# Second-layer self-attention: value projection delayed by one group, and the loading and splitting of the value, output and BitLinear weights rescheduled

A Trainium2 kernel in raw Bass, reviewed for correctness before it was run.

## The reference

~~~python
import numpy as np
import jax
import jax.numpy as jnp
def _softmax(x, axis=-1):
    return jax.nn.softmax(x, axis=axis)
def _gelu(x):
    return jax.nn.gelu(x, approximate=True)
def _silu(x):
    return jax.nn.silu(x)
def _sigmoid(x):
    return jax.nn.sigmoid(x)
def _layernorm(x, axis=-1, eps=1e-05):
    m = jnp.mean(x, axis=axis, keepdims=True)
    v = jnp.var(x, axis=axis, keepdims=True)
    return (x - m) / jnp.sqrt(v + eps)
def _scatter_add(tgt, idx, src, axis=0):
    return tgt.at[idx].add(src)
def _segment_sum(src, seg, n):
    return jax.ops.segment_sum(src, seg, n)
kernel_name = 'mk_perceiver_d2_seqx_r4_b11586'
def setup_inputs(seed: int=0):
    np.random.seed(seed)
    _w = jnp.asarray
    def _rec_inputs():
        import jax
        import jax.numpy as jnp
        _rk = jax.random.key(seed)
        x = -0.0002928 + 1 * jax.random.normal(jax.random.fold_in(_rk, 1), (128, 32, 256), jnp.float32)
        _lenS = 32 - jax.random.randint(jax.random.fold_in(_rk, 7), (128,), 0, max(1, 32 // 4) + 1, jnp.int32)
        _lenS2 = 257 - jax.random.randint(jax.random.fold_in(_rk, 8), (128,), 0, max(1, 257 // 4) + 1, jnp.int32)
        _ctx_1024P = jax.random.normal(jax.random.fold_in(_rk, 11), (128, 16, 256), jnp.float32)
        _ctx_1024c = jax.random.dirichlet(jax.random.fold_in(_rk, 511), 0.3 * jnp.ones((16,), jnp.float32), (128, 257))
        _ctx_1024t = jnp.einsum('bsk,bkd->bsd', _ctx_1024c, _ctx_1024P)
        _ctx_1024t = _ctx_1024t * jax.lax.rsqrt(jnp.mean(jnp.square(_ctx_1024t)) + 1e-12) * 0.953939
        ctx_1024 = -1.39393e-06 + 0.999914 * (_ctx_1024t + 0.3 * jax.random.normal(jax.random.fold_in(_rk, 611), (128, 257, 256), jnp.float32))
        return (x, ctx_1024)
    x, ctx_1024 = _rec_inputs()
    def _L0_xattn_setup():
        import jax, jax.numpy as jnp
        import numpy as np
        DIM = 256
        NUM_HEADS = 16
        HEAD_DIM = DIM // NUM_HEADS
        key = jax.random.key(seed)
        ks = jax.random.split(key, 11)
        B, N, C = (2, 512, DIM)
        s = 1.0 / np.sqrt(C)
        inp = {'q': jax.random.normal(ks[0], (B, N, C), jnp.float32), 'k': jax.random.normal(ks[1], (B, N, C), jnp.float32), 'v': jax.random.normal(ks[2], (B, N, C), jnp.float32), 'Wq': jax.random.normal(ks[3], (C, C), jnp.float32) * s, 'bq': jnp.zeros((C,), jnp.float32), 'Wk': jax.random.normal(ks[4], (C, C), jnp.float32) * s, 'bk': jnp.zeros((C,), jnp.float32), 'Wv': jax.random.normal(ks[5], (C, C), jnp.float32) * s, 'bv': jnp.zeros((C,), jnp.float32), 'Wo': jax.random.normal(ks[6], (C, C), jnp.float32) * s, 'bo': jnp.zeros((C,), jnp.float32)}
        return inp
    _L0_xattn_all = _L0_xattn_setup()
    _L0_xattn_in = {k: v for k, v in _L0_xattn_all.items() if k in ('Wq', 'bq', 'Wk', 'bk', 'Wv', 'bv', 'Wo', 'bo')}
    del _L0_xattn_all
    def _L0_attn_setup():
        import jax, jax.numpy as jnp
        import numpy as np
        B, T, E, H = (2, 512, 256, 16)
        HD = E // H
        def _xavier(key, shape):
            limit = float(np.sqrt(6.0 / (shape[0] + shape[1])))
            return jax.random.uniform(key, shape, dtype=jnp.float32, minval=-limit, maxval=limit)
        key = jax.random.key(seed)
        kx, kq, kk, kv = jax.random.split(key, 4)
        return {'x': jax.random.normal(kx, (B, T, E), dtype=jnp.float32), 'w_Q': _xavier(kq, (E, E)), 'w_K': _xavier(kk, (E, E)), 'w_V': _xavier(kv, (E, E))}
    _L0_attn_all = _L0_attn_setup()
    _L0_attn_in = {k: v for k, v in _L0_attn_all.items() if k in ('w_Q', 'w_K', 'w_V')}
    del _L0_attn_all
    def _L0_ffn_setup():
        import jax, jax.numpy as jnp
        import numpy as np
        from jax import lax
        DIM = 256
        HID = 512
        E = 8
        K = 2
        B, T = (2, 128)
        key = jax.random.key(seed)
        ks = jax.random.split(key, 5)
        scale = 1.0 / np.sqrt(DIM)
        x = jax.random.normal(ks[0], (B, T, DIM), dtype=jnp.float32)
        router_w = jax.random.normal(ks[1], (E, DIM), dtype=jnp.float32) * scale
        w_gate = jax.random.normal(ks[2], (E, HID, DIM), dtype=jnp.float32) * scale
        w_up = jax.random.normal(ks[3], (E, HID, DIM), dtype=jnp.float32) * scale
        w_down = jax.random.normal(ks[4], (E, DIM, HID), dtype=jnp.float32) * (1.0 / np.sqrt(HID))
        return {'x': x, 'router_w': router_w, 'w_gate': w_gate, 'w_up': w_up, 'w_down': w_down}
    _L0_ffn_all = _L0_ffn_setup()
    _L0_ffn_in = {k: v for k, v in _L0_ffn_all.items() if k in ('router_w', 'w_gate', 'w_up', 'w_down')}
    del _L0_ffn_all
    def _L1_xattn_setup():
        import jax, jax.numpy as jnp
        import numpy as np
        N_HEADS = 16
        def _split(x, n_heads):
            b, s, d = x.shape
            return x.reshape(b, s, n_heads, d // n_heads).transpose(0, 2, 1, 3)
        key = jax.random.key(seed)
        k1, k2, k3, k4, k5 = jax.random.split(key, 5)
        B, S, D = (4, 512, 256)
        q = jax.random.normal(k1, (B, S, D), dtype=jnp.float32)
        k = jax.random.normal(k2, (B, S, D), dtype=jnp.float32)
        v = jax.random.normal(k3, (B, S, D), dtype=jnp.float32)
        Wq = jax.random.normal(k4, (D, D), dtype=jnp.float32) * D ** (-0.5)
        Wo = jax.random.normal(k5, (D, D), dtype=jnp.float32) * D ** (-0.5)
        return {'q': q, 'k': k, 'v': v, 'Wq': Wq, 'Wo': Wo}
    _L1_xattn_all = _L1_xattn_setup()
    _L1_xattn_in = {k: v for k, v in _L1_xattn_all.items() if k in ('Wq', 'Wo')}
    del _L1_xattn_all
    def _L1_attn_setup():
        import jax, jax.numpy as jnp
        import numpy as np
        NUM_HEADS = 16
        HEAD_DIM = 64
        NEG_INF = -1000000000.0
        def rotary_embedding(x, seq_len, head_dim):
            positions = jnp.arange(seq_len)
            dim_pairs = jnp.arange(0, head_dim, 2)
            freqs = 1.0 / 10000.0 ** (dim_pairs / head_dim)
            angles = positions[:, None] * freqs[None, :]
            cos = jnp.cos(angles)[:, None, :]
            sin = jnp.sin(angles)[:, None, :]
            x1 = x[..., ::2]
            x2 = x[..., 1::2]
            out1 = x1 * cos - x2 * sin
            out2 = x1 * sin + x2 * cos
            return jnp.stack([out1, out2], axis=-1).reshape(x.shape)
        key = jax.random.key(seed)
        k1, k2, k3 = jax.random.split(key, 3)
        batch, seq_len, embed_dim = (2, 512, 256)
        x = jax.random.normal(k1, (batch, seq_len, embed_dim), dtype=jnp.float32)
        W_qkv = jax.random.normal(k2, (embed_dim, 3 * NUM_HEADS * HEAD_DIM), dtype=jnp.float32) * 0.02
        W_out = jax.random.normal(k3, (NUM_HEADS * HEAD_DIM, embed_dim), dtype=jnp.float32) * 0.02
        return {'x': x, 'W_qkv': W_qkv, 'W_out': W_out}
    _L1_attn_all = _L1_attn_setup()
    _L1_attn_in = {k: v for k, v in _L1_attn_all.items() if k in ('W_qkv', 'W_out')}
    del _L1_attn_all
    def _L1_ffn_setup():
        import jax, jax.numpy as jnp
        import numpy as np
        EPS = 1e-08
        key = jax.random.key(seed)
        kx, kw = jax.random.split(key)
        x = jax.random.normal(kx, (8, 1024, 256), dtype=jnp.float32)
        weight = jax.random.normal(kw, (256, 256), dtype=jnp.float32) * (1.0 / np.sqrt(256))
        return {'x': x, 'weight': weight}
    _L1_ffn_all = _L1_ffn_setup()
    _L1_ffn_in = {k: v for k, v in _L1_ffn_all.items() if k in ('weight',)}
    del _L1_ffn_all
    return {'x': x, 'ctx_1024': ctx_1024, 'L0_xattn_Wq': _L0_xattn_in['Wq'], 'L0_xattn_bq': _L0_xattn_in['bq'], 'L0_xattn_Wk': _L0_xattn_in['Wk'], 'L0_xattn_bk': _L0_xattn_in['bk'], 'L0_xattn_Wv': _L0_xattn_in['Wv'], 'L0_xattn_bv': _L0_xattn_in['bv'], 'L0_xattn_Wo': _L0_xattn_in['Wo'], 'L0_xattn_bo': _L0_xattn_in['bo'], 'L0_attn_w_Q': _L0_attn_in['w_Q'], 'L0_attn_w_K': _L0_attn_in['w_K'], 'L0_attn_w_V': _L0_attn_in['w_V'], 'L0_ffn_router_w': _L0_ffn_in['router_w'], 'L0_ffn_w_gate': _L0_ffn_in['w_gate'], 'L0_ffn_w_up': _L0_ffn_in['w_up'], 'L0_ffn_w_down': _L0_ffn_in['w_down'], 'L1_xattn_Wq': _L1_xattn_in['Wq'], 'L1_xattn_Wo': _L1_xattn_in['Wo'], 'L1_attn_W_qkv': _L1_attn_in['W_qkv'], 'L1_attn_W_out': _L1_attn_in['W_out'], 'L1_ffn_weight': _L1_ffn_in['weight']}
def reference(x, ctx_1024, L0_xattn_Wq, L0_xattn_bq, L0_xattn_Wk, L0_xattn_bk, L0_xattn_Wv, L0_xattn_bv, L0_xattn_Wo, L0_xattn_bo, L0_attn_w_Q, L0_attn_w_K, L0_attn_w_V, L0_ffn_router_w, L0_ffn_w_gate, L0_ffn_w_up, L0_ffn_w_down, L1_xattn_Wq, L1_xattn_Wo, L1_attn_W_qkv, L1_attn_W_out, L1_ffn_weight):
    import jax
    import jax.numpy as jnp
    def _L0_xattn_ref(q, k, v, Wq, bq, Wk, bk, Wv, bv, Wo, bo):
        import jax, jax.numpy as jnp
        import numpy as np
        DIM = 256
        NUM_HEADS = 16
        HEAD_DIM = DIM // NUM_HEADS
        B, Nq, C = q.shape
        Nkv = k.shape[1]
        H, D = (NUM_HEADS, HEAD_DIM)
        qh = (q @ Wq.T + bq).reshape(B, Nq, H, D).transpose(0, 2, 1, 3)
        kh = (k @ Wk.T + bk).reshape(B, Nkv, H, D).transpose(0, 2, 1, 3)
        vh = (v @ Wv.T + bv).reshape(B, Nkv, H, D).transpose(0, 2, 1, 3)
        scale = D ** (-0.5)
        attn = jax.nn.softmax(jnp.einsum('bhqd,bhkd->bhqk', qh, kh) * scale, axis=-1)
        out = jnp.einsum('bhqk,bhkd->bhqd', attn, vh)
        out = out.transpose(0, 2, 1, 3).reshape(B, Nq, C)
        return out @ Wo.T + bo
    def _L0_attn_ref(x, w_Q, w_K, w_V):
        import jax, jax.numpy as jnp
        import numpy as np
        B, T, E, H = (2, 512, 256, 16)
        HD = E // H
        def _xavier(key, shape):
            limit = float(np.sqrt(6.0 / (shape[0] + shape[1])))
            return jax.random.uniform(key, shape, dtype=jnp.float32, minval=-limit, maxval=limit)
        Bs, Ts, Es = x.shape
        q = (x @ w_Q).reshape(Bs, Ts, H, HD).transpose(0, 2, 1, 3)
        k = (x @ w_K).reshape(Bs, Ts, H, HD).transpose(0, 2, 1, 3)
        v = (x @ w_V).reshape(Bs, Ts, H, HD).transpose(0, 2, 1, 3)
        scores = jnp.einsum('bhtd,bhsd->bhts', q, k) / jnp.sqrt(jnp.asarray(HD, x.dtype))
        probs = jax.nn.softmax(scores, axis=-1)
        attn = jnp.einsum('bhts,bhsd->bhtd', probs, v)
        return attn.transpose(0, 2, 1, 3).reshape(Bs, Ts, H * HD)
    def _L0_ffn_ref(x, router_w, w_gate, w_up, w_down):
        import jax, jax.numpy as jnp
        import numpy as np
        from jax import lax
        DIM = 256
        HID = 512
        E = 8
        K = 2
        B, T = (2, 128)
        Bb, Tt, D = x.shape
        N = Bb * Tt
        xf = x.reshape(N, D)
        logits = xf @ router_w.T
        routing = jax.nn.softmax(logits, axis=-1)
        top_w, top_i = lax.top_k(routing, K)
        top_w = top_w / jnp.sum(top_w, axis=-1, keepdims=True)
        combine = jnp.zeros((N, E), dtype=x.dtype)
        combine = combine.at[jnp.arange(N)[:, None], top_i].add(top_w)
        g = jnp.einsum('nd,ehd->neh', xf, w_gate)
        u = jnp.einsum('nd,ehd->neh', xf, w_up)
        h = jax.nn.silu(g) * u
        y = jnp.einsum('neh,edh->ned', h, w_down)
        out = jnp.einsum('ned,ne->nd', y, combine)
        return out.reshape(Bb, Tt, D)
    def _L1_xattn_ref(q, k, v, Wq, Wo):
        import jax, jax.numpy as jnp
        import numpy as np
        N_HEADS = 16
        def _split(x, n_heads):
            b, s, d = x.shape
            return x.reshape(b, s, n_heads, d // n_heads).transpose(0, 2, 1, 3)
        d_model = q.shape[-1]
        d_k = d_model // N_HEADS
        Q = _split(q @ Wq.T, N_HEADS)
        K = _split(k @ Wq.T, N_HEADS)
        V = _split(v @ Wq.T, N_HEADS)
        scores = jnp.einsum('bhqd,bhkd->bhqk', Q, K) / jnp.sqrt(jnp.asarray(d_k, Q.dtype))
        attn = jax.nn.softmax(scores, axis=-1)
        out = jnp.einsum('bhqk,bhkd->bhqd', attn, V)
        b, h, s, dk = out.shape
        out = out.transpose(0, 2, 1, 3).reshape(b, s, h * dk)
        return out @ Wo.T
    def _L1_attn_ref(x, W_qkv, W_out):
        import jax, jax.numpy as jnp
        import numpy as np
        NUM_HEADS = 16
        HEAD_DIM = 64
        NEG_INF = -1000000000.0
        def rotary_embedding(x, seq_len, head_dim):
            positions = jnp.arange(seq_len)
            dim_pairs = jnp.arange(0, head_dim, 2)
            freqs = 1.0 / 10000.0 ** (dim_pairs / head_dim)
            angles = positions[:, None] * freqs[None, :]
            cos = jnp.cos(angles)[:, None, :]
            sin = jnp.sin(angles)[:, None, :]
            x1 = x[..., ::2]
            x2 = x[..., 1::2]
            out1 = x1 * cos - x2 * sin
            out2 = x1 * sin + x2 * cos
            return jnp.stack([out1, out2], axis=-1).reshape(x.shape)
        batch, seq_len, embed_dim = x.shape
        qkv = jnp.einsum('bse,ef->bsf', x, W_qkv)
        qkv = qkv.reshape(batch, seq_len, 3, NUM_HEADS, HEAD_DIM)
        q, k, v = (qkv[:, :, 0], qkv[:, :, 1], qkv[:, :, 2])
        q = rotary_embedding(q, seq_len, HEAD_DIM)
        k = rotary_embedding(k, seq_len, HEAD_DIM)
        scale = 1.0 / jnp.sqrt(jnp.asarray(HEAD_DIM, dtype=x.dtype))
        scores = jnp.einsum('bqhd,bkhd->bhqk', q, k) * scale
        mask = jnp.tril(jnp.ones((seq_len, seq_len), dtype=bool))[None, None, :, :]
        scores = jnp.where(mask, scores, NEG_INF)
        weights = jax.nn.softmax(scores, axis=-1)
        out = jnp.einsum('bhqk,bkhd->bqhd', weights, v)
        out = out.reshape(batch, seq_len, NUM_HEADS * HEAD_DIM)
        return jnp.einsum('bsf,fe->bse', out, W_out)
    def _L1_ffn_ref(x, weight):
        import jax, jax.numpy as jnp
        import numpy as np
        EPS = 1e-08
        w_scale = jnp.mean(jnp.abs(weight)) + EPS
        u = weight / w_scale
        w_quant = u + jax.lax.stop_gradient(jnp.clip(jnp.round(u), -1.0, 1.0) - u)
        a_scale = jnp.max(jnp.abs(x), axis=-1, keepdims=True) + EPS
        z = jnp.clip(x / a_scale * 127.0, -128.0, 127.0)
        a_quant = z + jax.lax.stop_gradient(jnp.round(z) - z)
        y = jnp.einsum('bsi,oi->bso', a_quant, w_quant)
        y = y * (w_scale * a_scale / 127.0)
        return y
    x = x + _L0_xattn_ref(_layernorm(x, axis=-1), ctx_1024, ctx_1024, L0_xattn_Wq, L0_xattn_bq, L0_xattn_Wk, L0_xattn_bk, L0_xattn_Wv, L0_xattn_bv, L0_xattn_Wo, L0_xattn_bo)
    x = x + _L0_attn_ref(_layernorm(x, axis=-1), L0_attn_w_Q, L0_attn_w_K, L0_attn_w_V)
    x = x + _L0_ffn_ref(_layernorm(x, axis=-1), L0_ffn_router_w, L0_ffn_w_gate, L0_ffn_w_up, L0_ffn_w_down)
    x = x + _L1_xattn_ref(_layernorm(x, axis=-1), ctx_1024, ctx_1024, L1_xattn_Wq, L1_xattn_Wo)
    x = x + _L1_attn_ref(_layernorm(x, axis=-1), L1_attn_W_qkv, L1_attn_W_out)
    x = x + _L1_ffn_ref(_layernorm(x, axis=-1), L1_ffn_weight)
    return x
_drawn_inputs = setup_inputs
def setup_inputs(seed=0):
    import zlib
    import numpy as np
    out = dict(_drawn_inputs(seed))
    spreads = {'L0_xattn_bq': (0.0, 0.1),
     'L0_xattn_bk': (0.0, 0.1),
     'L0_xattn_bv': (0.0, 0.1),
     'L0_xattn_bo': (0.0, 0.1)}
    factors = {}
    for name, (base, spread) in spreads.items():
        noise = np.random.default_rng([zlib.crc32(name.encode()), seed]).standard_normal(out[name].shape)
        drawn = base * np.exp(spread * noise) if base else spread * noise
        out[name] = jnp.asarray(drawn.astype(out[name].dtype))
    for name, factor in factors.items():
        out[name] = (out[name] * factor).astype(out[name].dtype)
    return out
~~~

## The kernel before

This version passed the check below.

Parts that the change does not touch are left out, as marked.

~~~python
from contextlib import ExitStack
import numpy as np
import concourse.bass as bass
from concourse import mybir
F32 = mybir.dt.float32
F32R = mybir.dt.float32r
BF16 = mybir.dt.bfloat16
U32 = mybir.dt.uint32
I32 = mybir.dt.int32
ALU = mybir.AluOpType
ACT = mybir.ActivationFunctionType
AX_X = mybir.AxisListType.X
P = 128
B, T, D = 128, 32, 256
S = 257
S_EVEN = S + 1
KD = D // P
H = 16
BPG = P // T
G = B * T // P
GPS = 4
SB = -(-S // 32)
SP = SB * 32
SG = G // GPS
BPS = BPG * GPS
HPH = H // KD
XD = D // H
HG = 4
E, HID = 8, 512
KH = HID // P
W_GATE = KD * HID
W_EXPERT = 2 * W_GATE + KH * D
N_SPLIT = E * 2 * KD
N_TILES = 2 * B * T // P + E - 1
E_FIRST, E_SECOND = 3, 5
CHUNK, ROUTE_STEPS = 16, 13
READY = B - 25
D1 = 64
F1 = H * D1
QK, W_TILES = 2 * F1 // P, 3
LN_EPS = 1e-5
NEG_INF = -1e9
TABLES = {"ident": P, "pair_scale": 2, "causal": T, "cos": T, "sin": T, "ones": P, "below": P,
          "minus_half": GPS, "count": P, "from_end": 1}
ROUND = 1.5 * 2.0 ** 23
STAGES = ("x0", "s0", "moe", "x1", "s1")
CROSS = ("x0", "x1")
POOL_SPLIT = (("s1", "qkv0"), ("s1", "qkv2"), ("s1", "out"))
SELF = ("s0", "s1")
class Count:
    def __init__(self, nc, stack, name, events, by=1):
        self.sem, self.name, self.by = stack.enter_context(nc.semaphore(name)), name, by
        self.events = list(events)
        self.value = {e: by * (n + 1) for n, e in enumerate(self.events)}
        self.raised = 0
    def at(self, *event):
        assert self.events[self.raised] == event, (self.name, self.events[self.raised], event)
        self.raised += 1
        return self.sem, self.by
class Engine:
    def __init__(self, do):
        self.do, self.seen = do, {}
    def wait_ge(self, count, *event):
        value = count.value[event]
        if self.seen.get(count.name, 0) < value:
            self.do.wait_ge(count.sem, value)
            self.seen[count.name] = value
class Ring:
    def __init__(self, tiles):
        self.tiles, self.n, self.emptied, self.holds = tiles, 0, [None] * len(tiles), {}
    def take(self, what, count, *event):
        slot = self.n % len(self.tiles)
        self.n += 1
        before, self.emptied[slot] = self.emptied[slot], (count, *event)
        self.holds[what] = self.tiles[slot]
        return self.tiles[slot], before
# ... lines 77 to 85 left out
class Signals:
    def __init__(self, nc, stack):
# ... lines 88 to 126 left out
        self.t_v_placed = [count(f"t_v_placed{i}", grid(s[i::2], h), 16) for i in range(2)]
        half = range(F1 // 512)
        self.s_v = count("s_v", grid(("s1",), g, half))
        self.s_score, self.s_max, self.s_shift, self.s_exp, self.s_probT, self.s_inv, self.s_pv, self.s_out = (
            count("s_" + n, grid(SELF, g)) for n in ("score", "max", "shift", "exp", "probT", "inv", "pv", "out"))
# ... lines 132 to 138 left out
            "from_token", "to_pair"))])
        chunk, tile = range(2 * G // CHUNK), range(N_TILES)
        self.row_hot, self.tile_hot, self.coded_row, self.coded_group, self.decoded = (
            count(n, grid(chunk)) for n in ("row_hot", "tile_hot", "coded_row", "coded_group", "decoded"))
        self.e_in = count("e_in", grid(range(E), ("lo", "others")) + [("gate_hi",), ("up_hi",)], 16)
        self.gate_in = count("gate_in", grid(range(N_SPLIT)), 16)
        self.gate_left = count("gate_left", grid(range(N_SPLIT), ("hi", "lo")), 16)
        self.x_fetched = [count(f"x_fetched{i}", grid(tile[i::4]), 16) for i in range(4)]
        self.y_left = [count(f"y_left{i}", grid(tile[i::3]), 16) for i in range(3)]
        self.x_inT, self.x_in_lo = count("x_inT", grid(tile)), count("x_in_lo", grid(tile))
        self.x_turned, self.gate_ps, self.up_ps, self.silu, self.hid, self.hid_turned, self.hidT, self.y_ps, self.y = (
            count(n, grid(tile)) for n in (
                "x_turned", "gate_ps", "up_ps", "silu", "hid", "hid_turned", "hidT", "y_ps", "y"))
        self.y_in, self.y_scaled, self.y_half, self.y_added, self.y_first = count("y_in", grid(s, ("x", 0, 1)), 16), count("y_scaled", grid(s[1:], range(2))), count("y_half", grid(s[1:])), count("y_added", grid(s[1:])), count("y_first", grid(range(2)))
        blocks = range(SG * QK)
        self.r_qkv_ps = count("r_qkv_ps", [event for n in range(1 - GPS, G) for event in [
            *[("qk", m) for m in range((n + GPS - 1) * GPS, (n + GPS) * GPS) if m in blocks], *[("v", n, c) for c in half if n >= 0]]])
        self.r_w, self.r_rot = count("r_w", grid(blocks)), count("r_rot", grid(blocks))
        self.r_moved = [count(f"r_moved{i}", grid(blocks[i::W_TILES], range(2)), 16) for i in range(W_TILES)]
        self.s_masked = count("s_masked", grid(g))
        self.a_hi, self.a_lo = (count("a_" + n, grid(g, (1, 0))) for n in ("hi", "lo"))
        self.a_o_ps, self.s_x1 = count("a_o_ps", grid(g)), count("s_x1", grid(g))
        self.bit_w_in, self.bit_w, self.bit_sum = count("bit_w_in", [()], 16), count("bit_w", grid(range(6))), count("bit_sum", [()])
        self.bit_stats, self.bit_aggr, self.bit_T, self.bit_zT, self.bit_y_ps, self.bit_x = (
            count("bit_" + n, grid(g)) for n in ("stats", "aggr", "T", "zT", "y_ps", "x"))
        self.bit_rstd = count("bit_rstd", grid(s, ("rstd", "shift")))
        self.bit_var, self.bit_xn, self.bit_top, self.bit_a, self.bit_inv, self.bit_back, self.bit_z0, \
            self.bit_z1, self.bit_z = (count("bit_" + n, grid(s)) for n in (
                "var", "xn", "top", "a", "inv", "back", "z0", "z1", "z"))
        self.stored = count("stored", grid(s), 16)
def grid(*ranges):
    out = [()]
# ... lines 171 to 185 left out
class Split:
    def __init__(self, nc, stack, name, shape, tiles=None):
        self.hi, self.lo = tiles or [stack.enter_context(nc.sbuf_tensor(f"{name}_{part}", shape, F32R)) for part in ("hi", "lo")]
    def pair(self, at):
        return at(self.hi), at(self.lo)
class Weight(Split):
    def __init__(self, nc, stack, s, tag, name, dram, stages, tiles=None):
# ... lines 193 to 197 left out
        self.columns = int(np.prod(shape[1:])) // len(stages)
    def load(self, sp):
        for i, stage in enumerate(self.stages):
            sp.do.dma_start(stage[:, 0:self.columns], self.dram[:, i * self.columns:(i + 1) * self.columns]).then_inc(
                *self.s.w_in[self.tag, self.name].at(i))
    def split_hi(self, act, *some):
        for i, stage in enumerate(self.stages):
# ... lines 205 to 208 left out
            act.do.activation(self.hi[:, c], stage[:, 0:self.columns], ACT.Copy).then_inc(*self.s.w_hi.at(self.tag, self.name, i))
    def split_lo(self, engine, *some):
        for i, stage in enumerate(self.stages):
            if some and i not in some:
# ... lines 213 to 224 left out
class LayerNorm:
    def __init__(self, nc, stack, s, tag, X, consts, dest, buffers=1, on_act=False, tiles=None, held=1):
        self.s, self.tag, self.X, self.consts, self.dest, self.held = s, tag, X, consts, dest, held
        self.c, self.on_act = s.norms[tag], on_act
        t = tiles or (lambda n, shape: stack.enter_context(nc.sbuf_tensor(f"ln_{n}_{tag}", shape, F32)))
# ... lines 230 to 308 left out
class Gates:
    STEP, BEGIN = 3, 10
    def __init__(self, nc, stack, s, experts):
        self.s, self.experts = s, experts
        self.hi_out = [nc.dram_tensor(f"{n}_hi_out", (P, E * W_GATE), F32, kind="Internal").ap() for n in ("gate", "up")]
        self.lo_out = nc.dram_tensor("lo_out", (P, N_SPLIT * HID), F32, kind="Internal").ap()
    def allocate(self, nc, stack):
        self.whole = stack.enter_context(nc.sbuf_tensor("gate_whole", [P, HID], F32))
        self.hi = stack.enter_context(nc.sbuf_tensor("gate_hi", [P, HID], F32R))
    def step(self, i, delay):
        p, j = divmod(i - self.BEGIN, self.STEP)
        return p if j == delay and 0 <= p < N_SPLIT else None
    def load(self, sp, p):
        e, k = divmod(p, 2 * KD)
        if p:
            sp.wait_ge(self.s.gate_left, p - 1, "lo")
        sp.do.dma_start(self.whole[:, :], self.experts[e][:, k * HID:(k + 1) * HID]).then_inc(*self.s.gate_in.at(p))
    def split_hi(self, act, p):
# ... lines 327 to 329 left out
        act.do.activation(self.hi[:, :], self.whole[:, :], ACT.Copy).then_inc(*self.s.w_hi.at("gate", p))
    def split_lo(self, pool, p):
        pool.wait_ge(self.s.w_hi, "gate", p)
        pool.do.tensor_tensor(self.whole[:, :].bitcast(F32R), self.whole[:, :], self.hi[:, :].bitcast(F32), ALU.subtract).then_inc(
# ... lines 334 to 349 left out
class Ready:
    END = 229344
    def __init__(self, nc, s, X, consts, mats):
# ... lines 353 to 367 left out
        self.xT = part(ctx + w, KD * GPS * P, KD)
    def load(self, sp, names):
        for n in names:
            sp.do.dma_start(self.w[n], self.mats[n]).then_inc(*self.s.w_in["s0", n].at(0))
# ... lines 372 to 377 left out
class Opening:
    EARLY = 3
    def __init__(self, nc):
# ... lines 381 to 391 left out
        self.ctxT = [Split(nc, None, None, None, pieces[2 * i:2 * i + 2]) for i in range(3)]
        self.stages = [loaded[:, i:i + F1] for i in (2 * ctx, 2 * ctx + F1, 0, F1, 2 * F1, 3 * F1)]
    def allocate(self, nc, stack, s, X, consts, mats):
        assert nc.sbuf_base == self.offset
        stack.enter_context(nc.sbuf_tensor("opening", [P, self.size], F32))
        split = self.split
        self.ps = stack.enter_context(nc.psum_tensor("ps_score_x1", [P, HG, 512], F32))
        self.xT = Split(nc, stack, "xT_first", [P, KD, GPS * P])
        self.ln = LayerNorm(nc, stack, s, "s1", X, consts, self.xT, on_act=True)
        self.wq = Weight(nc, stack, s, "s1", "qkv0", mats[0], self.stages[0:2], [split[:, i * KD * F1:(i + 1) * KD * F1] for i in range(2)])
        self.wkv = [Weight(nc, stack, s, "s1", f"qkv{i}", mats[i], self.stages[2 * i:2 * i + 2], (None, None)) for i in (1, 2)]
    def project(self, pe, s, c, bank):
        self.ln.await_turned(pe, 0)
        self.wq.await_split(pe)
        split_product(pe, bank, lambda k: self.wq.part(k, c * P, (c + 1) * P),
                      lambda k: self.xT.pair(lambda a: a[:, k, :]), KD).then_inc(*s.r_qkv_ps.at("qk", c))
    def load(self, sp, s, X, x_left, w, ctx, y_out):
        sp.wait_ge(s.up_ps, N_TILES - 1)
        sp.do.dma_start(X[:, 0:GPS, :], x_left[:, 0:GPS, :]).then_inc(*s.y_in.at(0, "x"))
# ... lines 411 to 418 left out
class CrossAttention:
    def __init__(self, nc, stack, s, tag, X, ctx, consts, mats, biases, first, share=None, y_out=None, x_left=None, gates=None, opening=None, ready=None):
# ... lines 421 to 424 left out
        def sb(name, shape, dt=F32):
            return stack.enter_context(nc.sbuf_tensor(f"{name}_{tag}", shape, dt))
# ... lines 427 to 453 left out
        self.v_out = [nc.dram_tensor(f"v_out{i}_{tag}", (P, HG * SB * (XD + 1)), F32, kind="Internal").ap()
                      for i in range(4)] if self.v_is_k else None
        self.y_in = opening.y_in if opening else None
        self.ps = opening.ps if opening else stack.enter_context(nc.psum_tensor(f"ps_score_{tag}", [P, HG, 512], F32))
        self.banks = Ring([stack.enter_context(nc.psum_tensor(f"ps_{i}_{tag}", [P, 512], F32)) for i in range(3)])
        self.ps_v = stack.enter_context(nc.psum_tensor(f"ps_v_{tag}", [P, 2, HG, XD + 1], F32))
        assert not ready or nc.sbuf_base <= ready.limit
    def sync(self, sp):
# ... lines 462 to 508 left out
        if not self.opening:
            for n in self.of_ctx:
                self.w[n].load(sp)
        for b in range(self.opening.EARLY if self.opening else 0, BPG):
            load_ctx(b)
        if self.first:
            load_constants, load_x = self.first
            load_constants(sp)
            self.w["q"].load(sp)
        sp.do.dma_start(self.w_out[:, :, :], self.w_out_dram).then_inc(*s.w_in[tag, "o"].at(0))
        for b in range(BPG, 2 * BPG):
# ... lines 520 to 525 left out
        for i in range(B + 1):
# ... lines 527 to 537 left out
            if self.opening and i == B - BPS:
                sp.wait_ge(s.y_added, SG - 1)
                self.opening.wq.load(sp)
            if self.gates:
                piece = self.gates.step(i, 0)
                if piece is not None:
                    self.gates.load(sp, piece)
                piece = self.gates.step(i, 2)
                if piece is not None:
                    self.gates.leave(sp, piece)
            if self.ready and i in (B - 6, B - 2):
                sp.wait_ge(s.ctx_hi, tag, i + 1)
                sp.wait_ge(s.ctx_lo, tag, i + 1)
                self.ready.load(sp, "qk" if i == B - 6 else "v")
        if self.opening:
            sp.wait_ge(s.ctx_hi, tag, B - 1)
            sp.wait_ge(s.ctx_lo, tag, B - 1)
            self.opening.wkv[0].load(sp)
    def tensor(self, pe):
        s, tag, w, banks = self.s, self.tag, self.w, self.banks
        def project_q(n, m):
            bank, emptied = banks.take(("q", n, m), s.q, tag, n, m, 1)
            self.ln.await_turned(pe, n)
            if emptied:
                pe.wait_ge(*emptied)
            w["q"].await_split(pe)
            split_product(pe, bank[:, :], lambda k: w["q"].part(k, m * P, (m + 1) * P),
                          lambda k: self.xT.pair(lambda t: t[:, k, :]), KD).then_inc(*s.q_ps.at(tag, n, m))
        def project_k(b, m):
            bank, emptied = banks.take(("k", b, m), s.k, tag, b, m)
            pe.wait_ge(s.ctx_hi, tag, b)
            pe.wait_ge(s.ctx_lo, tag, b)
            pe.wait_ge(s.pad, tag)
# ... lines 571 to 573 left out
            split_product(pe, bank[:, 0:S_EVEN], lambda k: w["k"].part(k, m * P, (m + 1) * P),
                          lambda k: self.ctxT[b % 3].pair(lambda t: t[:, k, 0:S_EVEN]), KD).then_inc(*s.k_ps.at(tag, b, m))
        def project_v(b, j):
            bank, emptied = banks.take(("v", b, j), s.v, tag, b, j)
            pe.wait_ge(s.ctx_hi, tag, b)
# ... lines 579 to 626 left out
        for b in range(2):
            if not self.v_is_k:
                for half in range(2):
                    project_v(b, half)
            for m in range(KD):
                project_k(b, m)
# ... lines 633 to 637 left out
        for i in range(B + self.lag + 4):
# ... lines 639 to 649 left out
            if i + 2 < B:
                if not self.v_is_k:
                    for half in range(2):
                        project_v(i + 2, half)
                for m in range(KD):
                    project_k(i + 2, m)
# ... lines 656 to 767 left out
    def vector(self, dve):
        s, tag, banks = self.s, self.tag, self.banks
        def find_max(b, half):
            dve.wait_ge(s.score, tag, b)
            if b >= 2:
# ... lines 773 to 1061 left out
class ExpertWeights:
    def __init__(self, nc, stack):
        self.nc, self.free = nc, nc.sbuf_base + E_FIRST * W_EXPERT * 4
        self.end = nc.sbuf_base + E * W_EXPERT * 4
        self.tile = stack.enter_context(nc.sbuf_tensor("w_moe", [P, E * W_EXPERT], F32))
# ... lines 1067 to 1070 left out
class SelfAttention0:
    def __init__(self, nc, stack, s, X, consts, ready, w):
        self.s, self.X, self.consts = s, X, consts
        def sb(name, shape, dt=F32):
            return stack.enter_context(nc.sbuf_tensor(f"{name}_s0", shape, dt))
# ... lines 1076 to 1086 left out
        self.ps = stack.enter_context(nc.psum_tensor("ps_score_s0", [P, HG, 512], F32))
        self.ps_v = [stack.enter_context(nc.psum_tensor(f"ps_v{i}_s0", [P, 512], F32)) for i in range(2)]
# ... lines 1089 to 1202 left out
class Router:
    def __init__(self, nc, stack, s, X, consts, mats, kept, xn_out, x_left):
        self.s, self.X, self.consts, self.mats, self.kept, self.xn_out, self.x_left = s, X, consts, mats, kept, xn_out, x_left
        def sb(name, shape, dt=F32):
            return stack.enter_context(nc.sbuf_tensor(f"{name}_moe", shape, dt))
# ... lines 1208 to 1213 left out
        self.top, self.which, self.which_f = sb("top", [P, GPS, 8]), sb("which", [P, GPS, 8], U32), sb("which_f", [P, GPS, 2])
    def load(self, sp):
        sp.wait_ge(self.s.v_zero, "s0")
        sp.do.dma_start(self.router[:, :, 0:E], self.mats["router"]).then_inc(*self.s.w_in["moe", "router"].at(0))
# ... lines 1218 to 1295 left out
class Routed:
    def __init__(self, nc, stack):
        keep = lambda n, shape, dt=F32: stack.enter_context(nc.sbuf_tensor(f"{n}_routed", shape, dt))
        self.hot, self.both, self.share = keep("hot", [P, 2, G, E]), keep("both", [P, SG, 2 * GPS + 1, E], BF16), keep("share", [P, 2, G])
class Places:
    def __init__(self, nc, stack, s, consts, both):
        self.s, self.consts, self.both = s, consts, both
        keep = lambda n, shape, dt=F32: stack.enter_context(nc.sbuf_tensor(f"{n}_placed", shape, dt))
# ... lines 1304 to 1331 left out
class SelfAndRouter:
    def __init__(self, nc, stack, s, X, consts, mats, ready, routed, places, w, xn_out, x_left, gates):
# ... lines 1334 to 1336 left out
        self.banks = Ring([stack.enter_context(nc.psum_tensor(f"ps_{i}_s0", [P, 512], F32)) for i in range(2)])
# ... lines 1338 to 1475 left out
class Experts:
    def __init__(self, nc, stack, s, X, consts, gates, routed, places, w, xn_out, y_out, load_next):
# ... lines 1478 to 1480 left out
        def sb(name, shape, dt=F32):
            return stack.enter_context(nc.sbuf_tensor(f"{name}_moe", shape, dt))
        def ps(name):
            return stack.enter_context(nc.psum_tensor(f"ps_{name}_moe", [P, 512], F32))
        self.w, self.gate_hi = w.tile, stack.enter_context(nc.sbuf_tensor("w_hi_moe", [P, E * W_GATE], F32R))
# ... lines 1486 to 1493 left out
        with ExitStack() as planning:
            def scratch(name, shape, dt=F32):
                return planning.enter_context(nc.sbuf_tensor(f"{name}_moe", shape, dt))
# ... lines 1497 to 1750 left out
class BitLinear:
    def __init__(self, nc, stack, s, X, consts, weight, banks, out):
        self.s, self.X, self.consts, self.weight, self.banks, self.out = s, X, consts, weight, banks, out
        def sb(name, shape, dt=F32):
            return stack.enter_context(nc.sbuf_tensor(f"{name}_bit", shape, dt))
# ... lines 1756 to 1763 left out
        self.zT = [sb(f"zT{i}", [P, D], BF16) for i in range(3)]
    def load(self, sp):
        sp.do.dma_start(self.w32[:, :], self.weight.rearrange("p a b -> p (a b)")).then_inc(*self.s.bit_w_in.at())
    def store(self, sp, i):
# ... lines 1768 to 1870 left out
class SelfAttention1:
    def __init__(self, nc, stack, s, X, consts, mats, out, opening):
        self.s, self.X, self.consts = s, X, consts
        tag = self.tag = "s1"
        def sb(name, shape, dt=F32):
            return stack.enter_context(nc.sbuf_tensor(f"{name}_{tag}", shape, dt))
        self.xT = [opening.xT, Split(nc, stack, f"xT1_{tag}", [P, KD, GPS * P])]
        self.ln = opening.ln
        self.cells = sb("cells", [P, QK, GPS, P])
        self.w_tiles, self.moved = ([sb(f"{n}{i}", [P, GPS * P]) for i in range(W_TILES)] for n in ("w", "moved"))
        self.NB = F1 // 512
        self.v = opening.stages[0:2]
        self.t = softmax_tiles(sb, [opening.stages[i][:, c:c + H * T] for i in (4, 5) for c in (0, H * T)])
        attnT = nc.alloc_sbuf_tensor_at("attnT_s1", [P, 2 * F1], F32R, offset=opening.offset)
        self.attnT = Split(nc, None, None, None, [attnT[:, i * F1:(i + 1) * F1] for i in range(2)])
        self.R = R = P // D1
        order = HeadOrder(R, lambda r, n: n * R + r)
        halves = stack.enter_context(nc.psum_tensor(f"ps_halves_{tag}", [P, BPG, 512], F32))
        self.banks = Ring([opening.ps[:, i, :] for i in range(HG)])
        self.out = halves[:, :, 256:512].rearrange("p b (n q) -> p b n q", q=T)
        self.soft = SelfSoftmax(s, order, self.t, halves[:, 0:R, 0:order.NH * T].rearrange("p r (n q) -> p r n q", q=T),
                                D1 ** -0.5, consts["causal"][:, :])
        self.bit = BitLinear(nc, stack, s, X, consts, mats["bit"], self.banks, out)
        flat = lambda a: a[:, :, :].rearrange("p a b -> p (a b)")
        self.wqkv = [opening.wq, *opening.wkv]
        for i in (1, 2):
            self.wqkv[i].hi, self.wqkv[i].lo = [stack.enter_context(nc.sbuf_tensor(f"w_qkv{i}_s1_{part}", [P, KD * F1], F32R))
                                                for part in ("hi", "lo")]
        self.wout = Weight(nc, stack, s, tag, "out", mats["out"], [flat(a) for a in self.bit.xn])
    def out_part(self, c):
        return self.out[:, 2 * c:2 * c + 2, :, :]
    def attn_part(self, t, c):
        return t[:, :].rearrange("p (n b q) -> p b n q", n=H // 2, q=T)[:, 2 * c:2 * c + 2, :, :]
    def cell(self, m):
        n, part, a = m // QK, m % QK // GPS, m % GPS
        return self.cells[:, a * GPS:(a + 1) * GPS, part, :] if n % 2 else self.cells[:, a * GPS + part, :, :]
    def cell_of(self, g, m):
        n, of, part, a = g // GPS, g % GPS, m // GPS, m % GPS
        return self.cells[:, a * GPS + of, part, :] if n % 2 else self.cells[:, a * GPS + part, of, :]
    def blocks(self, g):
        return [m for m in range((g + GPS - 1) * GPS, (g + GPS) * GPS) if m < SG * QK]
    def steps(self):
        for g in range(1 - GPS, G + 2 + 2 * GPS):
            n, part = divmod(g + GPS - 1, GPS)
            done, jd = divmod(g - GPS - 2, GPS)
            yield g, 0 <= g < G, 1 <= g <= G, 2 <= g < G + 2, n + 1, part, done, jd, g - GPS - 5
    def sync(self, sp):
        s = self.s
        self.wqkv[2].load(sp)
        self.wout.load(sp)
        self.bit.load(sp)
        for g, now, before, out, n, part, done, jd, last in self.steps():
            for m in self.blocks(g):
                e = m % W_TILES
                sp.wait_ge(s.r_w, m)
                if m >= W_TILES:
                    sp.wait_ge(s.r_rot, m - W_TILES)
                for x in range(2):
                    sp.do.dma_start(self.moved[e][x::2, :], self.w_tiles[e][1 - x::2, :]).then_inc(*s.r_moved[e].at(m, x))
            if 0 <= last < G and last % GPS == GPS - 1:
                self.bit.store(sp, last // GPS)
        sp.wait_ge(s.stored, SG - 1)
    def tensor(self, pe):
        s, tag, banks = self.s, self.tag, self.banks
        def project(m):
            n, i, c = m // QK, m % QK // (QK // 2), m % (QK // 2)
            bank, emptied = banks.take(("qk", m), s.r_w, m)
            if m < len(banks.tiles):
                return
            self.ln.await_turned(pe, n)
            if emptied:
                pe.wait_ge(*emptied)
            self.wqkv[i].await_split(pe)
            split_product(pe, bank[:, :], lambda k: self.wqkv[i].part(k, c * P, (c + 1) * P),
                          lambda k: self.xT[n % 2].pair(lambda a: a[:, k, :]), KD).then_inc(*s.r_qkv_ps.at("qk", m))
        def project_v(g, c):
            n, j = g // GPS, g % GPS
            bank, emptied = banks.take(("v", g, c), s.s_v, tag, g, c)
            self.ln.await_turned(pe, n)
            if emptied:
                pe.wait_ge(*emptied)
            self.wqkv[2].await_split(pe)
            split_product(pe, bank[:, :], lambda k: self.xT[n % 2].pair(lambda a: a[:, k, j * P:(j + 1) * P]),
                          lambda k: self.wqkv[2].part(k, c * 512, (c + 1) * 512), KD).then_inc(*s.r_qkv_ps.at("v", g, c))
        def q_k(g):
            at = lambda m: (lambda b, r: self.cell_of(g, m)[r * D1:(r + 1) * D1, b * T:(b + 1) * T])
            return [(n, at(n), at(QK // 2 + n)) for n in range(self.soft.order.NH)]
        def project_out(g):
            bank, emptied = banks.take(("o", g), s.s_x1, g)
            pe.wait_ge(s.a_hi, g, 0)
            pe.wait_ge(s.a_lo, g, 0)
            if emptied:
                pe.wait_ge(*emptied)
            self.wout.await_split(pe)
            split_product(pe, bank[:, 0:D], lambda k: self.attnT.pair(lambda a: a[:, k * P:(k + 1) * P]),
                          lambda k: self.wout.part(k, 0, D), F1 // P).then_inc(*s.a_o_ps.at(g))
        for g, now, before, out, n, part, done, jd, last in self.steps():
            if g == 2:
                self.bit.sum_weight(pe)
            if before:
                pe.wait_ge(s.r_rot, (g - 1) // GPS * QK + QK - 1)
                if g >= 3:
                    pe.wait_ge(s.a_lo, g - 3, 0)
                self.soft.scores(pe, g - 1, q_k)
            for m in self.blocks(g):
                project(m)
            if out:
                pe.wait_ge(s.s_v, tag, g - 2, self.NB - 1)
                if before:
                    pe.wait_ge(s.s_masked, g - 1)
                self.soft.weigh(pe, g - 2, self.out, self.v[g % 2], D1)
            if now:
                project_v(g, 0)
                project_v(g, 1)
            if n < SG and part == 3:
                for k in range(KD):
                    self.ln.turn(pe, n, k, banks)
            if 0 <= last < G:
                self.bit.turn(pe, last)
            if out:
                project_out(g - 2)
            if 0 <= last < G:
                self.bit.product(pe, last)
    def scalar(self, act):
        s, tag, banks = self.s, self.tag, self.banks
        def prepare(i):
            for k in range(KD):
                if i >= 2:
                    act.wait_ge(s.r_qkv_ps, "v", (i - 1) * GPS - 1, self.NB - 1)
                self.ln.keep_hi(act, i, k, banks, self.xT[i % 2])
        def keep_v(g, c):
            act.wait_ge(s.r_qkv_ps, "v", g, c)
            if g >= 2:
                act.wait_ge(s.s_pv, tag, g - 2)
            act.do.activation(self.v[g % 2][:, c * 512:(c + 1) * 512], banks["v", g, c][:, :], ACT.Copy).then_inc(
                *s.s_v.at(tag, g, c))
        def attn_hi(g, c):
            act.wait_ge(s.s_pv, tag, g)
            if g:
                act.wait_ge(s.a_o_ps, g - 1)
            act.do.activation(self.attn_part(self.attnT.hi, c), self.out_part(c), ACT.Copy).then_inc(*s.a_hi.at(g, c))
        for w in self.wqkv[1:]:
            w.split_hi(act)
        for g, now, before, out, n, part, done, jd, last in self.steps():
            if 0 <= done < SG and jd == 1:
                self.bit.scale_on_act(act, done)
            if g == 1:
                self.wout.split_hi(act)
            if before:
                self.soft.exponent(act, g - 1)
            if out:
                attn_hi(g - 2, 1)
                attn_hi(g - 2, 0)
            if now:
                keep_v(g, 0)
                keep_v(g, 1)
            if n < SG and part == 3:
                prepare(n)
            if 0 <= last < G:
                self.bit.keep_turned(act, last)
            if 1 < n < SG and part == 2:
                self.ln.scale_on_act(act, n)
    def vector(self, dve):
        s, tag, banks = self.s, self.tag, self.banks
        def prepare(i):
            for k in range(KD):
                if i >= 2:
                    dve.wait_ge(s.r_qkv_ps, "v", (i - 1) * GPS - 1, self.NB - 1)
                self.ln.keep_lo(dve, i, k, banks, self.xT[i % 2])
        def rotate(m):
            by_batch = lambda a: a.rearrange("p (n q) -> p n q", q=T)
            n, part, bank = m // QK, m % QK // GPS, banks["qk", m]
            dve.wait_ge(s.r_qkv_ps, "qk", m)
            if n:
                dve.wait_ge(s.s_score, tag, (n - 1) * GPS + part)
            cos = self.consts["cos"].unsqueeze(1).unsqueeze(1).to_broadcast([P, GPS, BPG, T])
            dve.do.tensor_tensor(self.cell(m).rearrange("p g (b q) -> p g b q", q=T),
                                 bank[:, :].rearrange("p (g b q) -> p g b q", g=GPS, q=T), cos, ALU.mult)
            if m >= W_TILES:
                dve.wait_ge(s.r_moved[m % W_TILES], m - W_TILES, 1)
            sin = self.consts["sin"].unsqueeze(1).to_broadcast([P, GPS * BPG, T])
            dve.do.tensor_tensor(by_batch(self.w_tiles[m % W_TILES][:, :]), by_batch(bank[:, :]), sin, ALU.mult).then_inc(*s.r_w.at(m))
        def attn_lo(g, c):
            dve.wait_ge(s.s_pv, tag, g)
# ... lines 2055 to 2057 left out
            dve.do.tensor_tensor(self.attn_part(self.attnT.lo, c), self.out_part(c), self.attn_part(self.attnT.hi, c).bitcast(F32),
                                 ALU.subtract).then_inc(*s.a_lo.at(g, c))
        for g, now, before, out, n, part, done, jd, last in self.steps():
            if g == 1:
                self.bit.sum_rows(dve)
            if g == 2:
                self.bit.quantise_weight(dve)
            if before:
                self.soft.mask(dve, g - 1)
            for m in self.blocks(g):
                rotate(m)
            if g == 1 - GPS:
                self.wqkv[1].split_lo(dve)
            if out:
                attn_lo(g - 2, 1)
# ... lines 2073 to 2075 left out
            if 1 < n < SG and part < 2:
                for i in (2 * part, 2 * part + 1):
                    self.ln.take_stats(dve, n, i)
            if 0 <= done < SG and jd == 1:
                self.bit.quantise(dve, done)
            if 0 <= done < SG and jd == 2:
                self.bit.round_z(dve, done)
            if n < SG and part == 3:
                prepare(n)
            if 0 <= g - 3 < G:
                self.bit.take_stats(dve, g - 3)
            if out:
                dve.wait_ge(s.a_o_ps, g - 2)
                dve.do.tensor_tensor(self.X[:, g - 2, :], self.X[:, g - 2, :], banks["o", g - 2][:, 0:D], ALU.add).then_inc(
                    *s.s_x1.at(g - 2))
            if 0 <= last < G:
                self.bit.add(dve, last)
    def gpsimd(self, pool):
        s = self.s
        def rotate(m):
            e, cell = m % W_TILES, self.cell(m)
            pool.wait_ge(s.r_w, m)
            pool.wait_ge(s.r_moved[e], m, 1)
            pool.do.tensor_tensor(cell, cell, self.moved[e][:, :].rearrange("p (g q) -> p g q", g=GPS), ALU.add).then_inc(*s.r_rot.at(m))
        self.wqkv[2].split_lo(pool)
        for g, now, before, out, n, part, done, jd, last in self.steps():
            if g == 1:
                self.wout.split_lo(pool)
            for m in self.blocks(g):
                rotate(m)
            if 1 < n < SG and part == 1:
                self.ln.root(pool, n)
            if 0 <= g - 3 < G and (g - 3) % GPS == GPS - 1:
                self.bit.root(pool, (g - 3) // GPS)
def build(nc, a, out):
    with ExitStack() as stack:
        def sb(name, shape):
            return stack.enter_context(nc.sbuf_tensor(name, shape, F32))
        s = Signals(nc, stack)
        X = sb("X", [P, G, D])
        table = sb("constants", list(a["tables"].shape))
        starts = np.cumsum([0, *TABLES.values()])
        consts = {n: table[:, c:c + w] for (n, w), c in zip(TABLES.items(), starts.tolist())}
        biases = {n: sb("bias_" + n, [P, w]) for n, w in (("q", KD), ("k", KD), ("v", HG), ("o", D))}
        routed = Routed(nc, stack)
        xn_out, y_out = (nc.dram_tensor(n, (r, D), F32, kind="Internal").ap() for n, r in (("xn_out", B * T), ("y_out", 2 * B * T)))
# ... lines 2122 to 2152 left out
        x_left = nc.dram_tensor("x_left", (P, G, D), F32, kind="Internal").ap()
# ... lines 2154 to 2159 left out
        def load_next(sp):
            opening.load(sp, s, X, x_left, a["x1_q"], a["ctx"], y_out)
        with ExitStack() as both:
            w = ExpertWeights(nc, both)
# ... lines 2164 to 2168 left out
        with ExitStack() as late:
# ... lines 2170 to 2173 left out
            with ExitStack() as own:
                run(SelfAttention1(nc, own, s, X, consts, {"out": a["s1_out"], "bit": a["bit_weight"]}, out, opening))
def tables():
    rows = np.arange(P)
# ... lines 2178 to 2183 left out
    out = {
# ... lines 2185 to 2191 left out
        "count": np.tile(rows, (P, 1)),
# ... lines 2193 to 2197 left out
BATCHES = np.arange(B).reshape(B // 8, 4, 2).transpose(0, 2, 1).reshape(-1)
def lay_out(i):
# ... lines 2200 to 2203 left out
    piece, row = np.arange(KD)[:, None], np.arange(P)[None, :]
    qk = columns(8 * piece + 2 * (row // T) + row // XD % 2, row % XD)
    self_qk = columns(4 * (row // T) + 2 * piece + row // XD % 2, row % XD)
    self_v = columns(4 * (2 * piece + row % T // XD) + row // T, row % XD)
# ... lines 2208 to 2211 left out
    a = {
        "x": i["x"][BATCHES].reshape(G, P, D).transpose(1, 0, 2),
        "ctx": i["ctx_1024"].transpose(0, 2, 1).reshape(G, BPG, KD, P, S).transpose(0, 3, 1, 2, 4),
        "x0_q": pieces(i["L0_xattn_Wq"].T[:, qk]), "x0_k": pieces(i["L0_xattn_Wk"].T[:, qk]),
        "x0_v": pieces(i["L0_xattn_Wv"].T[:, v]), "x0_o": i["L0_xattn_Wo"].T[o].reshape(P, HG, D),
        "b_q": i["L0_xattn_bq"][qk].reshape(KD, P).T, "b_k": i["L0_xattn_bk"][qk].reshape(KD, P).T,
        "b_v": i["L0_xattn_bv"][o].reshape(P, HG), "b_o": i["L0_xattn_bo"],
        "s0_q": pieces(i["L0_attn_w_Q"][:, self_qk]), "s0_k": pieces(i["L0_attn_w_K"][:, self_qk]),
        "s0_v": pieces(i["L0_attn_w_V"][:, self_v]),
        "moe_router": pieces(i["L0_ffn_router_w"].T),
        "moe_experts": np.stack([np.concatenate([pieces(m.T).reshape(P, -1) for m in ms], axis=1) for ms in zip(
            i["L0_ffn_w_gate"], i["L0_ffn_w_up"], i["L0_ffn_w_down"])]),
        "x1_q": pieces(i["L1_xattn_Wq"].T[:, qk]), "x1_o": i["L1_xattn_Wo"].T[o].reshape(P, HG, D),
        "s1_qkv": np.stack([pieces(m) for m in np.split(i["L1_attn_W_qkv"], 3, axis=1)]),
        "s1_out": pieces(i["L1_attn_W_out"]),
# ... lines 2227 to 2229 left out
def kernel(**inputs):
# ... lines 2231 to 2234 left out
    aps = {n: nc.dram_tensor(n, t.shape, F32, kind="ExternalInput").ap() for n, t in arrays.items()}
    out = nc.dram_tensor("out", (P, G, D), F32, kind="ExternalOutput").ap()
# ... lines 2237 to 2241 left out
~~~

## The change

The value projection of each group now runs one step later (`V_LAG = 1`), beside the scores of the same group, so the value weights are needed only at step 1. The third QKV weight is now loaded at the tail of the second cross-attention, right behind the second one. The output and BitLinear weights are loaded a few steps into the stage, and Pool rotates the first sixteen query/key blocks before it splits the low parts of the value and output weights. The aim is a shorter ramp at the start of the stage with unchanged arithmetic.

~~~diff
--- before.py
+++ after.py
@@ -36,9 +36,9 @@
 CHUNK, ROUTE_STEPS = 16, 13
 READY = B - 25
 D1 = 64
 F1 = H * D1
-QK, W_TILES = 2 * F1 // P, 3
+QK, W_TILES, V_LAG = 2 * F1 // P, 3, 1
 LN_EPS = 1e-5
 NEG_INF = -1e9
 TABLES = {"ident": P, "pair_scale": 2, "causal": T, "cos": T, "sin": T, "ones": P, "below": P,
           "minus_half": GPS, "count": P, "from_end": 1}
@@ -150,10 +150,10 @@
             count(n, grid(tile)) for n in (
                 "x_turned", "gate_ps", "up_ps", "silu", "hid", "hid_turned", "hidT", "y_ps", "y"))
         self.y_in, self.y_scaled, self.y_half, self.y_added, self.y_first = count("y_in", grid(s, ("x", 0, 1)), 16), count("y_scaled", grid(s[1:], range(2))), count("y_half", grid(s[1:])), count("y_added", grid(s[1:])), count("y_first", grid(range(2)))
         blocks = range(SG * QK)
-        self.r_qkv_ps = count("r_qkv_ps", [event for n in range(1 - GPS, G) for event in [
-            *[("qk", m) for m in range((n + GPS - 1) * GPS, (n + GPS) * GPS) if m in blocks], *[("v", n, c) for c in half if n >= 0]]])
+        self.r_qkv_ps = count("r_qkv_ps", [event for n in range(1 - GPS, G + V_LAG) for event in [
+            *[("qk", m) for m in range((n + GPS - 1) * GPS, (n + GPS) * GPS) if m in blocks], *[("v", n - V_LAG, c) for c in half if n >= V_LAG]]])
         self.r_w, self.r_rot = count("r_w", grid(blocks)), count("r_rot", grid(blocks))
         self.r_moved = [count(f"r_moved{i}", grid(blocks[i::W_TILES], range(2)), 16) for i in range(W_TILES)]
         self.s_masked = count("s_masked", grid(g))
         self.a_hi, self.a_lo = (count("a_" + n, grid(g, (1, 0))) for n in ("hi", "lo"))
@@ -551,9 +551,10 @@
                 self.ready.load(sp, "qk" if i == B - 6 else "v")
         if self.opening:
             sp.wait_ge(s.ctx_hi, tag, B - 1)
             sp.wait_ge(s.ctx_lo, tag, B - 1)
-            self.opening.wkv[0].load(sp)
+            for w in self.opening.wkv:
+                w.load(sp)
     def tensor(self, pe):
         s, tag, w, banks = self.s, self.tag, self.w, self.banks
         def project_q(n, m):
             bank, emptied = banks.take(("q", n, m), s.q, tag, n, m, 1)
@@ -1912,22 +1913,22 @@
     def steps(self):
         for g in range(1 - GPS, G + 2 + 2 * GPS):
             n, part = divmod(g + GPS - 1, GPS)
             done, jd = divmod(g - GPS - 2, GPS)
-            yield g, 0 <= g < G, 1 <= g <= G, 2 <= g < G + 2, n + 1, part, done, jd, g - GPS - 5
+            yield g, 0 <= g - V_LAG < G, 1 <= g <= G, 2 <= g < G + 2, n + 1, part, done, jd, g - GPS - 5
     def sync(self, sp):
         s = self.s
-        self.wqkv[2].load(sp)
-        self.wout.load(sp)
-        self.bit.load(sp)
         for g, now, before, out, n, part, done, jd, last in self.steps():
             for m in self.blocks(g):
                 e = m % W_TILES
                 sp.wait_ge(s.r_w, m)
                 if m >= W_TILES:
                     sp.wait_ge(s.r_rot, m - W_TILES)
                 for x in range(2):
                     sp.do.dma_start(self.moved[e][x::2, :], self.w_tiles[e][1 - x::2, :]).then_inc(*s.r_moved[e].at(m, x))
+            if g == -1:
+                self.wout.load(sp)
+                self.bit.load(sp)
             if 0 <= last < G and last % GPS == GPS - 1:
                 self.bit.store(sp, last // GPS)
         sp.wait_ge(s.stored, SG - 1)
     def tensor(self, pe):
@@ -1979,10 +1980,10 @@
                 if before:
                     pe.wait_ge(s.s_masked, g - 1)
                 self.soft.weigh(pe, g - 2, self.out, self.v[g % 2], D1)
             if now:
-                project_v(g, 0)
-                project_v(g, 1)
+                project_v(g - V_LAG, 0)
+                project_v(g - V_LAG, 1)
             if n < SG and part == 3:
                 for k in range(KD):
                     self.ln.turn(pe, n, k, banks)
             if 0 <= last < G:
@@ -2021,10 +2022,10 @@
             if out:
                 attn_hi(g - 2, 1)
                 attn_hi(g - 2, 0)
             if now:
-                keep_v(g, 0)
-                keep_v(g, 1)
+                keep_v(g - V_LAG, 0)
+                keep_v(g - V_LAG, 1)
             if n < SG and part == 3:
                 prepare(n)
             if 0 <= last < G:
                 self.bit.keep_turned(act, last)
@@ -2096,11 +2097,11 @@
             e, cell = m % W_TILES, self.cell(m)
             pool.wait_ge(s.r_w, m)
             pool.wait_ge(s.r_moved[e], m, 1)
             pool.do.tensor_tensor(cell, cell, self.moved[e][:, :].rearrange("p (g q) -> p g q", g=GPS), ALU.add).then_inc(*s.r_rot.at(m))
-        self.wqkv[2].split_lo(pool)
         for g, now, before, out, n, part, done, jd, last in self.steps():
             if g == 1:
+                self.wqkv[2].split_lo(pool)
                 self.wout.split_lo(pool)
             for m in self.blocks(g):
                 rotate(m)
             if 1 < n < SG and part == 1:
~~~

## The check

The check is the build for the chip, then a run in the instruction-level simulator with its race detector on. The run must end, and the outputs must be finite and agree with the reference within bounds. The ways it can end:

A. it passes
B. a data race: two accesses to the same memory (SBUF, PSUM or DRAM) that nothing orders, a PSUM bank conflict among them
C. a semaphore race: a wait that different increments can meet, or an increment or clear that is not ordered with a wait and can change what the wait sees
D. deadlock or hang: instructions wait on each other for ever, whether the build finds the cycle, the simulator stops, or the run times out
E. NaN or inf turns up in an output or on the way
F. wrong values: finite, but they differ from the reference by more than the check allows
G. a read of memory that was never written or still holds another tile's data, or an access out of bounds
H. the build refuses the kernel: no space, an operand or instruction that the hardware rules do not allow, or a check of the builder such as low-precision accumulation
I. the chip stops the program with an error

## The review, before the run

Constants: G = 32, GPS = 4, QK = 16, SG = 8, NB = 2. Steps run from g = -3 to 41.

**Counts.** `r_qkv_ps` lists, for n = -3..32, four qk blocks (none after n = 28) and then `("v", n - 1, c)` for n ≥ 1. PE at step g projects its blocks and then `project_v(g - V_LAG, ...)`, with `now` true for g = 1..32. The orders agree, and the last event is v(31) at g = 32. `s_v` keeps its order. On Pool, `qkv2` is still split before `out`, as `POOL_SPLIT` lists them. Safe.

**v buffers.** `weigh(g-2)` reads `self.v[g % 2]`, which was filled at step g-1, and waits for `s_v`. `keep_v(g-1)` writes the other buffer after `s_pv(g-3)`. Safe.

**xT buffers.** `prepare(2)` at g = 4 overwrites `xT[0]` after `r_qkv_ps("v", 3, 1)`. That event is now raised in the same step, but PE issues `project_v(3)` before `ln.turn(2)`, so there is neither a cycle nor an overwrite. The same holds at g = 8, 12 and so on.

**PSUM ring.** At g = 1 the takes are qk16 to qk19 on slots 2, 3, 0, 1, then v(0,0) and v(0,1) on slots 2 and 3. The v takes wait for `r_w(16)` and `r_w(17)`, which DVE raises after `mask(0)`. No cycle.

**Early load.** Going by the visible offsets, `wkv[1]` lands in `loaded[:, 2*F1:4*F1]`, inside the two context buffers. The waits on `ctx_hi(B-1)` and `ctx_lo(B-1)` free both. Its semaphore is separate from that of `wkv[0]`. Safe.

**Late loads.** `wout` and `bit` are issued by SP at g = -1. ACT, Pool and DVE first need them at g = 1. SP waits there only for `r_w` up to 11 and `r_rot` up to 8. No deadlock.

**Staging of qkv2 against the softmax tiles.** This place deserves the least trust. `wkv[1]` stages through `self.stages[4:6]`. The softmax tiles are the same bytes: `self.t = softmax_tiles(sb, [opening.stages[i][:, c:c + H * T] for i in (4, 5) ...])`. So `wqkv[2].split_hi` and `split_lo` must finish reading before softmax(0) writes.

- `split_hi` on ACT: at g = 0 DVE runs `prepare(1)`, whose low part needs ACT's `keep_hi(1, k)`. ACT issues that after `split_hi` of qkv2. Hence DVE's `mask(0)` comes after it. Ordered.
- `split_lo` on Pool, before the change: it preceded every `rotate`. `r_rot(15)` therefore implied that it was done. PE waits `pe.wait_ge(s.r_rot, (g - 1) // GPS * QK + QK - 1)` before `scores(0)`, and `mask(0)` follows `s_score(0)`. The staging was protected only through this chain.
- `split_lo` on Pool, after the change: it runs at g == 1, after `rotate(15)` and before `rotate(16)`. `r_rot(15)` no longer covers it. PE's wait for this split is in `project_v(0)`, behind `scores(0)` in PE's program. DVE's earlier work (`rotate` 0–15, `self.wqkv[1].split_lo(dve)`, `prepare(1)`, `sum_rows`) shows no wait on Pool's step-1 work, and no wait was added.

So `r_rot(15)` releases two paths at once. One is Pool reading `stages[4]` and `stages[5]`, two operations of [128, 1024]. The other is PE `scores(0)`, then DVE `mask(0)`, writing a tile inside those stages. At about 2.6 cycles per element for two-input operations (the Trainium skill, "GPSIMD Engine Reference"), Pool needs roughly 4.4 µs. The scores may take about as long, so values might survive by luck, but nothing orders the read and the write.

The body of `SelfSoftmax.mask` is not shown. The wait of PE on `s_masked` before it writes the neighbouring columns of the same banks suggests that mask moves scores from PSUM to SBUF, so its destination should be one of these tiles. All four tiles passed alias the staging, and the later exp and transpose writes of softmax(0) show no wait on the Pool split either.

Numerics, shapes and SBUF allocation are unchanged.

Chances: A 0.16, B 0.74, C 0.02, D 0.03, E 0.01, F 0.02, G 0.01, H 0.01, I 0.00.

Forecast: B

## The result

The version failed with a data race.

~~~text
RaceCondition: Single-core race (core 0)
WRITE(loaded_16735) without proper synchronization with prior op READ(loaded_16735) which is Pool instruction #621, but this WRITE is only synchronized with Pool instructions through #620.
Prior Instruction I-51391 :  PL TensorTensor wait:S[w_hi]>=41 out=[dt.float32r@w_qkv2_s1_lo_set:[[2048, 128], [1, 1024]]] in=[dt.float32@loaded_16735_set+2048:[[6160, 128], [1, 1024]], dt.float32@w_qkv2_s1_hi_set:[[2048, 128], [1, 1024]]] op=AluOpType.subtract  update:S[gate_lo]++1
Current Instruction I-52943 : DVE TensorScalarPtr wait:S[s_score]>=33 out=[dt.float32@loaded_16735_set+2048:[[6160, 128], [1, 256]]] in=[dt.float32@ps_halves_s1_set:[[2048, 128], [1, 256]], 0.125, dt.float32@constants_set+130:[[615, 128], [0, 8], [1, 32]]] op0=AluOpType.mult reverse0=False op1=AluOpType.min reverse1=False apply_transpose=False is_tensor_scalar_addr=False is_scalar_tensor_tensor=True is_tensor_tensor_scan=False negate_second_output=False 
~~~

## The repair

A later version passed the same check. Against the failing version:

~~~diff
--- before.py
+++ after.py
@@ -1875,20 +1875,20 @@
         tag = self.tag = "s1"
         def sb(name, shape, dt=F32):
             return stack.enter_context(nc.sbuf_tensor(f"{name}_{tag}", shape, dt))
         self.xT = [opening.xT, Split(nc, stack, f"xT1_{tag}", [P, KD, GPS * P])]
         self.ln = opening.ln
         self.cells = sb("cells", [P, QK, GPS, P])
         self.w_tiles, self.moved = ([sb(f"{n}{i}", [P, GPS * P]) for i in range(W_TILES)] for n in ("w", "moved"))
         self.NB = F1 // 512
         self.v = opening.stages[0:2]
-        self.t = softmax_tiles(sb, [opening.stages[i][:, c:c + H * T] for i in (4, 5) for c in (0, H * T)])
-        attnT = nc.alloc_sbuf_tensor_at("attnT_s1", [P, 2 * F1], F32R, offset=opening.offset)
+        self.t = softmax_tiles(sb, [opening.stages[i][:, c:c + H * T] for i in (2, 3) for c in (0, H * T)])
+        attnT = nc.alloc_sbuf_tensor_at("attnT_s1", [P, 2 * F1], F32R, offset=opening.offset + 2 * F1 * 4)
         self.attnT = Split(nc, None, None, None, [attnT[:, i * F1:(i + 1) * F1] for i in range(2)])
         self.R = R = P // D1
         order = HeadOrder(R, lambda r, n: n * R + r)
         halves = stack.enter_context(nc.psum_tensor(f"ps_halves_{tag}", [P, BPG, 512], F32))
         self.banks = Ring([opening.ps[:, i, :] for i in range(HG)])
         self.out = halves[:, :, 256:512].rearrange("p b (n q) -> p b n q", q=T)
         self.soft = SelfSoftmax(s, order, self.t, halves[:, 0:R, 0:order.NH * T].rearrange("p r (n q) -> p r n q", q=T),
                                 D1 ** -0.5, consts["causal"][:, :])
         self.bit = BitLinear(nc, stack, s, X, consts, mats["bit"], self.banks, out)
~~~

## Why

**The fault.** The staging buffer of the value weights is also the softmax working memory, and the change removed what ordered the two uses. `wkv[1]` (weight `qkv2`) stages through `self.stages[4:6]`. The list `(2 * ctx, 2 * ctx + F1, 0, F1, 2 * F1, 3 * F1)` puts `stages[4]` at column 2048 of `loaded`, since F1 = 1024. The failing version builds `self.t` from stages `(4, 5)`, the same bytes.

**Reading the message.**
- The Pool instruction writes `w_qkv2_s1_lo` and reads 1024 columns of `loaded` at +2048. It is the first piece of `self.wqkv[2].split_lo(pool)`.
- The DVE instruction writes 256 columns of `loaded` at +2048 from `ps_halves_s1`, with a multiply by 0.125 (D1 ** -0.5) and a min against a constant. It waits for `s_score` >= 33. `s_score` counts 32 groups of s0 first, so 33 is group 0 of s1. This is `self.soft.mask(dve, 0)` at g = 1.
- DVE is covered through Pool #620. In Pool's program the work just before the split at g = 1 is `rotate(15)`, the last block of step 0. PE waits for that event before `scores(0)`: `pe.wait_ge(s.r_rot, (g - 1) // GPS * QK + QK - 1)`, which is block 15 at g = 1. The chain `rotate(15)`, `scores(0)`, `mask(0)` thus reaches DVE and stops one Pool instruction short of #621.

**What protected it before.** Two orders did, and the change removed both.
- Pool ran the split ahead of its loop, so `r_rot(15)` implied that it was done. Moving the call under `if g == 1:` puts it after `rotate(15)`.
- PE ran `project_v(0, 0)` at g = 0, and that calls `self.wqkv[2].await_split(pe)` before `scores(0)` at g = 1. With `V_LAG` = 1, `project_v(0, 0)` comes at g = 1, behind `scores(0)`.

By the printed program order, either edit alone would have left one of the two standing (not run).

**The repair.** The line that cures the race builds `self.t` from stages `(2, 3)`, the staging of `qkv1`. DVE makes that weight's low half itself at g = 1 - GPS, ahead of `mask(0)` in its own program. Blocks 8 to 15 are projected after `self.wqkv[i].await_split(pe)` with i = 1, and `r_rot(15)` depends on them. So `s_score` for group 0 now implies that `qkv1`'s staging has been read.

The second line moves `attnT` by `2 * F1 * 4` bytes, two stages. If `loaded` starts at `opening.offset`, which no printed line states but the exchange implies, `attnT` leaves stages 2 and 3 and takes over 4 and 5. Without this move the softmax tiles and `attnT` would share bytes.

The new place is ordered too. `attn_hi(0, ...)` and `attn_lo(0, ...)` wait for `s_pv` of group 0. `weigh` of group 0 follows PE's wait for `s_v(0, 1)`, which follows `project_v(0, 1)` and its `await_split` on `qkv2`. Pool's read is therefore ahead of every write to `attnT`.

This is a real cure, not a silenced check. It adds no wait and keeps the late split and the lag. Both lines belong to it, and nothing else was changed.

**Not settled.** The bodies of `await_split`, `split_lo` and `mask` are not printed. The message names one pair only. The second split piece and the other softmax tiles may have the same exposure where group 0 writes them before PE's wait in `project_v(0, 0)` orders the write; the code that would settle it is not printed, and no message shows it.

## On a chip

It could do harm on a chip: if DVE's masked scores land in the stage before Pool has read it, the low half of the overwritten columns of the value weights becomes a score minus the high half, and every value projection that uses those columns is wrong. This rests on the code and on the Trainium skill's page "Trainium Architecture — The Big Picture", which says that engines run in parallel, are ordered only by semaphores, and that unsynchronised access to the same memory is a real hazard. Whether the two windows actually overlap in time was not run.

## The review in hindsight

The review named the race that the tool reported: the same buffer, the same Pool read and the same DVE write. The deciding step was to see that `self.t` aliases stages 4 and 5, and then to ask what `r_rot(15)` still implied: "it runs at g == 1, after `rotate(15)` and before `rotate(16)`. `r_rot(15)` no longer covers it." The inference that mask writes one of those tiles was right.

One statement was wrong: "The staging was protected only through this chain." In the earlier version `now` was true at g = 0, so PE also called `self.wqkv[2].await_split(pe)` in `project_v(0, 0)` before it reached `scores(0)`. That was a second protection, and `V_LAG` removed it. The review noted that the PE wait now lies behind `scores(0)`, but did not credit the lag with having moved it there. The cause is the two edits together, not the Pool move alone.

## What to carry to other kernels

When a one-time step such as a weight split is moved later in an engine's program, list every semaphore event that used to come after it, and find who relied on such an event for more than its name says. Do the same when a consumer that waits for the step is delayed, since its wait may have protected whatever followed it in that engine's program. Where staging memory is used again under another name, trace each engine's first write of the new use back to each engine's last read of the old one. A repair can place the new use on memory whose last read is already ordered, with no added wait.
